# A change to a kernel

A Trainium2 kernel in raw Bass. Each change is traced through the code before it is run; then its result is given, and at the end why.

## The inputs

From the reference program:

~~~python
kernel_name = 'mk_adaln_d2_jaxref_r8_abd6d9'
~~~

The reference program's inputs, by name, type and shape:

~~~text
L0_attn_x: float32 [1, 1024, 256]
L0_attn_Wq: float32 [2048, 256]
L0_attn_Wk: float32 [512, 256]
L0_attn_Wv: float32 [512, 256]
L0_attn_Wo: float32 [256, 2048]
L0_attn_q_scale: float32 [128]
L0_attn_k_scale: float32 [128]
L0_ffn_w_gate: float32 [256, 64]
L0_ffn_w_shared_up: float32 [256, 128]
L0_ffn_w_shared_down: float32 [64, 256]
L0_ffn_w_up: float32 [64, 256, 64]
L0_ffn_w_down: float32 [64, 32, 256]
L0_c: float32 [1, 256]
L0_wmod: float32 [256, 1536]
L1_attn_log_A_diag: float32 [128]
L1_attn_B_mat: float32 [128, 256]
L1_attn_C_mat: float32 [256, 128]
L1_attn_D_vec: float32 [256]
L1_attn_ln_w: float32 [256]
L1_attn_ln_b: float32 [256]
L1_ffn_gate_weight: float32 [8, 256]
L1_ffn_gate_up_proj: float32 [8, 1024, 256]
L1_ffn_down_proj: float32 [8, 256, 512]
L1_c: float32 [1, 256]
L1_wmod: float32 [256, 1536]
~~~

## The kernel

This version passes the check below. Parts that the changes do not touch are left out, as marked.

~~~python
import concourse.bass as bass
from concourse import mybir
from contextlib import ExitStack
F32 = mybir.dt.float32
F32R = mybir.dt.float32r
BF16 = mybir.dt.bfloat16
I32 = mybir.dt.int32
U32 = mybir.dt.uint32
ALU = mybir.AluOpType
ACT = mybir.ActivationFunctionType
AX = mybir.AxisListType
P = 128
T, D = 1024, 256
NT = T // P
KC = D // P
# ... lines 16 to 18 left out
E1, H1, TOPK1 = 8, 512, 2
# ... lines 20 to 23 left out
PAIRS = TOPK1 * NT
SLOTS1 = P
NBE = 8
LEFT_OVER = 256
# ... lines 28 to 30 left out
NBL = (T // 2 * TOPK1 + LEFT_OVER + E1 * (SLOTS1 - 1)) // SLOTS1
NB1 = NBE + NBL
# ... lines 33 to 37 left out
EPS_LN = 1e-5
RSQRT_SEED = float(0x5F3759DF)
# ... lines 40 to 54 left out
UNITS = 2 * (1 + IT0)
NW = 7
NC0 = 4
SUMS = (0, 6)
# ... lines 59 to 153 left out
def program(nc, x_d, w_attn_d, w_out_d, qk_scale_d, gate0_d, ffn0_d, c_d, wmod_d, const_d,
            ssm_vec_d, bmat_d, cmat_d, lnwb_d, gate1_d, gate_up_d, down1_d, out_d, wt0_d, rows1_d, first_rows1_d, pairs1_d):
    ctx = ExitStack()
    def sem(name):
        return ctx.enter_context(nc.semaphore(name))
    def keep(name, shape, dt=F32):
        return ctx.enter_context(nc.sbuf_tensor(name, shape, dt))
    with ctx:
# ... lines 162 to 167 left out
        iota = keep("iota", [P, P])
        iota128 = keep("iota128", [P, NB1])
# ... lines 170 to 174 left out
        one = keep("one", [P, 1])
# ... lines 176 to 179 left out
        stat = keep("stat", [P, NT, 6])
        mv = keep("mv", [P, NT, 2])
        shift = keep("shift", [P, NT])
        rs_in = keep("rs_in", [P, NT * 5])
        rs_y = keep("rs_y", [P, NT * 5])
        rs_t = keep("rs_t", [P, NT * 5])
        def stage(*specs):
            with ExitStack() as s:
                return [s.enter_context(nc.sbuf_tensor(name, shape, dt)) for name, shape, dt in specs]
# ... lines 189 to 194 left out
        def weights(name, shape, dt=F32):
# ... lines 196 to 223 left out
        _, wmod, _, hT_a, _, xn_a, wmod1_t = stage(
# ... lines 225 to 228 left out
        HT = NT // 2
        xn_h = keep("xn_h", [P, HT, D])
# ... lines 231 to 233 left out
        sel = keep("sel", [P, HT, E0])
        eq = keep("eq", [P, HT, E0])
        ws = keep("ws", [P, HT, E0])
        wc = keep("wc", [P, HT, E0])
        sel_b = keep("sel_b", [P, NT, E0], BF16)
        top = keep("top", [P, NT, 8])
        topi = keep("topi", [P, NT, 8], U32)
        topf = keep("topf", [P, NT, 8])
# ... lines 242 to 256 stand in the diff
            ("fill", [P, E1, 4], F32), ("fill_key", [P, E1, 4], F32), ("picked", [P, E1, 4], F32),
            ("fill_top", [P, 8], F32), ("taken", [P, E1], F32),
            ("ends", [P, 4, E1], F32), ("count_i", [P, 2, E1], I32), ("pos_i", [P, 2, PAIRS], I32),
            ("in_block", [P, PAIRS], F32), ("block_at", [P, PAIRS], F32), ("block_end", [P, NBL, E1], F32),
# ... lines 261 to 267 stand in the diff
        wgate1 = keep("wgate1", [P, KC, E1])
        bT = keep("bT", [P, KC, NSTATE])
        cT = keep("cT", [P, D])
        hs = keep("hs", [P, T])
# ... lines 272 to 281 left out
        key1, sig1, place1, out1 = eights(key), eights(sig), eights(ws), eights(eq)
        ps = ctx.enter_context(nc.psum_tensor("ps", [P, 8, 512], F32))
        (setup_loaded, x_loaded, consts_ready, c_tanh, c_ready, mod_done, mod_ready, vec_step, ln_normed,
# ... lines 285 to 288 left out
         wo_scaled, y_added, kv_projected, key_sums, keys_copied, q_sums, r_spread, r_copied, o_normed) = [sem(n) for n in (
# ... lines 290 to 295 left out
        (gate_loaded, logits_done, logits_exp, shifted, sel_ready, counted, wc_ready,
         wc_transposed, wT_ready, wT_stored, w_ready, up_done, silu_done, gated, weighted,
         hid_hi_done, hid_lo_done, down_done, ssm_loaded, a_step, u_done, scanned, hc_done, z_ready,
         z_transposed, stored) = [sem(n) for n in (
# ... lines 300 to 303 left out
        w_raw_in = [sem(f"w_raw_in{b}") for b in range(NW)]
        wbc_in = [sem(f"wbc_in{b}") for b in range(NC0)]
        w_high = sem("w_high")
        xg_in = [sem(f"xg_in{b}") for b in range(NXG)]
        yo_out = [sem(f"yo_out{b}") for b in range(NYO)]
        y_in = [sem(f"y_in{b}") for b in range(4)]
        (w1_loaded, rows_stored, chosen_ready, counted1, map_ready, mapped, slots_ready, owners_ready, xg_transposed,
         xgT_ready, gate_done, value_done, fa1_done, hid1_done, hid_transposed, hidT_ready, expert_done,
         y_ready, y_summed) = [sem(n) for n in (
            "w1_loaded rows_stored chosen_ready counted1 map_ready mapped slots_ready owners_ready xg_transposed "
            "xgT_ready gate_done value_done fa1_done hid1_done hid_transposed hidT_ready expert_done "
            "y_ready y_summed").split()]
        w_scaled = sem("w_scaled")
        one_ready = sem("one_ready")
        first_mod_loaded = sem("first_mod_loaded")
        rest_mod_loaded = sem("rest_mod_loaded")
        mod1_loaded = sem("mod1_loaded")
        mod_copied = sem("mod_copied")
        banks_marked = sem("banks_marked")
# ... lines 323 to 328 stand in the diff
        x_rest_loaded = sem("x_rest_loaded")
        gates0_ready = sem("gates0_ready")
        cols_done = sem("cols_done")
        cols_copied = sem("cols_copied")
        sums_read = sem("sums_read")
        shift_ready = sem("shift_ready")
        rows_normed = sem("rows_normed")
        key_copied = sem("key_copied")
        x_kept = sem("x_kept")
        gates1_ready = sem("gates1_ready")
        x_shifted = sem("x_shifted")
        x_out = sem("x_out")
        def weighted_by(k):
            return 2 + k if k < IT0 else 3 + k
        def tiles_of(h):
            return range(4 * h, 4 * h + 4)
        block = ctx.enter_context(nc.Block())
        @block.sync
        def _(sp):
            sp.dma_start(ccol[:], c_d).then_inc(c_loaded, 16)
            sp.dma_start(wmod[:, :, 0:2 * D], wmod_d[:, 0, :, 0:2 * D]).then_inc(first_mod_loaded, 16)
            sp.dma_start(const[:], const_d).then_inc(setup_loaded, 16)
            sp.dma_start(wqkv_raw[:], w_attn_d[0]).then_inc(wqkv_raw_in, 16)
            sp.dma_start(qks[:], qk_scale_d).then_inc(scales_loaded, 16)
            sp.dma_start(wmod[:, :, 2 * D:], wmod_d[:, 0, :, 2 * D:]).then_inc(rest_mod_loaded, 16)
            sp.dma_start(wo_raw[:], w_out_d[0]).then_inc(wo_raw_in, 16)
            sp.dma_start(wmod1_t[:], wmod_d[:, 1, :, :]).then_inc(mod1_loaded, 16)
            for g in range(NG):
                if g < NG - 1:
                    sp.wait_ge(projected, g * NT + NT)
                    sp.dma_start(wqkv_raw[:], w_attn_d[g + 1]).then_inc(wqkv_raw_in, 16)
                if g > 0:
                    sp.wait_ge(wo_done, g * 4)
                    sp.dma_start(wo_raw[:], w_out_d[g]).then_inc(wo_raw_in, 16)
            def load_weights(u):
                if u >= NW:
                    sp.wait_ge(down_done, u - NW + 1)
                sp.dma_start(w_raw[:, u % NW, 1, :], ffn0_d[u % (1 + IT0)]).then_inc(w_raw_in[u % NW], 16)
            def load_gate_up(e):
                sp.dma_start(wgu[:, e, :], gate_up_d[:, e, :]).then_inc(w1_loaded, 16)
            rows0 = wt0_d.rearrange("(i e) t -> i e t", e=EPT0)
            combine_loads = [0]
            def load_combine(u):
# ... lines 372 to 374 left out
                if k >= NC0:
                    sp.wait_ge(weighted, weighted_by(k - NC0))
                sp.wait_ge(wT_stored, 16 * h + 16)
                sp.dma_start(wbc[:, k % NC0, :], rows0[i - 1][:, 512 * h:512 * h + 512].unsqueeze(1).to_broadcast(
                    [EPT0, H0, 512])).then_inc(wbc_in[k % NC0], 16)
            sp.wait_ge(scored, STEPS - PHASE)
            sp.wait_ge(square_sums, PHASES * 4)
            sp.wait_ge(key_sums, PHASES * 4)
            sp.dma_start(wgate[:], gate0_d).then_inc(gate_loaded, 16)
            for u in range(3):
                load_weights(u)
            sp.wait_ge(scored, STEPS)
            for u in range(3, 4):
                load_weights(u)
            sp.wait_ge(y_added, 4 * NG)
# ... lines 390 to 393 left out
            sp.dma_start(svec[:], ssm_vec_d).then_inc(ssm_loaded, 16)
            sp.dma_start(bT[:], bmat_d).then_inc(ssm_loaded, 16)
            sp.dma_start(cT[:], cmat_d).then_inc(ssm_loaded, 16)
            sp.dma_start(lnwb[:], lnwb_d.unsqueeze(0).to_broadcast([P, 2, D])).then_inc(ssm_loaded, 16)
            sp.dma_start(wgate1[:], gate1_d).then_inc(ssm_loaded, 16)
            for u in range(4, UNITS):
                if u + 3 >= NW and u + 3 < UNITS:
                    load_weights(u + 3)
                if u % (1 + IT0):
                    load_combine(u)
# ... lines 404 to 416 stand in the diff
            for hf in range(2):
                for k in range(TOPK1):
                    sp.dma_start(y_pair[k][:, 4 * hf:4 * hf + 4, :],
                                 pairs1[k, :, 4 * hf:4 * hf + 4, :]).then_inc(y_in[2 * hf + k], 16)
            out_rows = out_d.rearrange("(t p) d -> p t d", p=P)
            for hf in range(2):
                sp.wait_ge(x_out, hf + 1)
                sp.dma_start(out_rows[:, 4 * hf:4 * hf + 4, :], x[:, 4 * hf:4 * hf + 4, :]).then_inc(stored, 16)
            sp.wait_ge(stored, 32)
        @block.gpsimd
        def _(pool):
            nc.gpsimd.memset(one[:], 1.0).then_inc(one_ready, 1)
            pool.wait_ge(one_ready, 1)
            def split(raw, hi, lo, raw_in, value, high, high_value, ready):
# ... lines 431 to 435 left out
                nc.gpsimd.tensor_tensor(lo, raw, hi, ALU.subtract).then_inc(ready, 1)
            def outputs_low(m):
                pool.wait_ge(oT_hi_done, m + 1)
                nc.gpsimd.tensor_tensor(oT_lo[:, m % HPG, :], o_f[:], oT_hi[:, m % HPG, :],
                                        ALU.subtract).then_inc(oT_lo_done, 1)
# ... lines 441 to 452 left out
            def scale_down(u):
                b = u % NW
                pool.wait_ge(w_raw_in[b], 16 * (u // NW) + 16)
                nc.gpsimd.tensor_tensor(w_raw[:, b, 1, 4 * P:], w_raw[:, b, 1, 4 * P:], gates[:, 1, :],
                                        ALU.mult).then_inc(w_scaled, 1)
            def weights_low(u):
                b = u % NW
                pool.wait_ge(w_high, u + 1)
                nc.gpsimd.tensor_tensor(w_sp[:, b, 1, :], w_raw[:, b, 1, :], w_sp[:, b, 0, :],
                                        ALU.subtract).then_inc(w_ready, 1)
            def shifted_rows(h):
                pool.wait_ge(gates1_ready, 2)
                pool.wait_ge(x_kept, 2 * h + 2)
                nc.gpsimd.tensor_tensor(x_b[:, 4 * h:4 * h + 4, :], x[:, 4 * h:4 * h + 4, :],
                                        lnwb[:, 1:2, :].to_broadcast([P, HT, D]), ALU.add).then_inc(x_shifted, 1)
            pool.wait_ge(wqkv_high, 1)
            for cols in (slice(HPG * HD, QKV), slice(0, HPG * HD)):
                nc.gpsimd.tensor_tensor(wqkv_lo[:, :, cols], wqkv_raw[:, :, cols], wqkv_hi[:, :, cols],
                                        ALU.subtract).then_inc(wqkv_ready, 1)
# ... lines 472 to 535 left out
        def _(act):
# ... lines 537 to 548 left out
            nc.scalar.activation(iota[:], const[:, 3 * P:4 * P], ACT.Copy).then_inc(consts_ready, 1)
# ... lines 550 to 701 left out
            def gate_half(u):
# ... lines 703 to 705 left out
                nc.scalar.activation(fa[:, u % 2, :], ps[:, UPS[u % 2], :], ACT.Silu).then_inc(silu_done, 1)
            def gated_high(u):
                act.wait_ge(weighted, u + 1)
                if u >= 2:
                    act.wait_ge(down_done, u - 1)
                nc.scalar.activation(hid_hi[:, u % 2, :], fc[:, u % 2, :], ACT.Copy).then_inc(hid_hi_done, 1)
            for u in range(UNITS):
# ... lines 713 to 737 left out
                if u == 20:
                    act.wait_ge(x_kept, 2)
# ... lines 740 to 752 left out
            def chances(h):
                act.wait_ge(shifted, h + 1)
# ... lines 755 to 758 left out
            act.wait_ge(x_kept, 4)
            normalise_rows(5, (6, 7))
            act.wait_ge(logits_done, 3)
# ... lines 762 to 778 left out
            for b in range(NB1 + 1):
                if b < NB1:
                    act.wait_ge(gate_done, b + 1)
                    if b >= 2:
                        act.wait_ge(hid1_done, b - 1)
                    nc.scalar.activation(fa1[:, b % 2, :], ps[:, GATE1, :], ACT.Silu).then_inc(fa1_done, 1)
                if b > 0:
# ... lines 786 to 795 stand in the diff
                    chances(1)
# ... lines 797 to 805 stand in the diff
                                              ALU.mult, ALU.add))
            def cubic_step(tiles):
                v, y, t = (r[:, roots_of(tiles)] for r in (rs_in, rs_y, rs_t))
                link(nc.vector.tensor_tensor(t, y, y, ALU.mult))
                link(nc.vector.tensor_tensor(t, t, v, ALU.mult))
                link(nc.vector.scalar_tensor_tensor(t, t, -10.0 / 3.0, t, ALU.add, ALU.mult))
                link(nc.vector.scalar_tensor_tensor(y, t, 5.0, y, ALU.add, ALU.mult))
            def newton_step(tiles):
# ... lines 814 to 817 left out
            def of(tiles):
                return slice(tiles[0], tiles[-1] + 1)
# ... lines 820 to 824 left out
            def variances(tiles):
                for t in tiles:
                    ins = nc.vector.bn_aggr(mv[:, t, :], stat[:, t, :])
                link(ins)
                s = of(tiles)
                link(nc.vector.tensor_scalar(rs_in[:, roots_of(tiles)], mv[:, s, 1], EPS_LN, None, ALU.add))
                root_seed(roots_of(tiles), link)
            def roots_of(tiles):
                return slice(LNC + tiles[0], LNC + tiles[-1] + 1)
            def root_steps(tiles):
                cubic_step(tiles)
                newton_step(tiles)
            def shifts(tiles):
                s = of(tiles)
                nc.vector.scalar_tensor_tensor(shift[:, s], mv[:, s, 0], -1.0, rs_y[:, roots_of(tiles)], ALU.mult,
                                               ALU.mult).then_inc(shift_ready, 1)
            def normalise(src, dst, tiles):
                for t in tiles:
                    nc.vector.tensor_scalar(dst[:, t % dst.shape[1], :], src(t), mv[:, t, 0:1], rs_y[:, LNC + t:LNC + t + 1],
                                            ALU.subtract, ALU.mult).then_inc(ln_normed, 1)
# ... lines 845 to 850 left out
            def input_low(count, src, kc, s):
                dve.wait_ge(h_hi, count)
                nc.vector.tensor_tensor(hT_lo[:, kc, s], src, hT_hi[:, kc, s], ALU.subtract).then_inc(h_lo, 1)
# ... lines 854 to 860 left out
            nc.vector.tensor_copy(csb[:], csil[:].unsqueeze(2).to_broadcast([P, 4, P])).then_inc(c_ready, 1)
# ... lines 862 to 872 left out
            nc.vector.tensor_scalar(opc[:, 0, 0:4], ps[:, 0, 0:4], 1.0, None, ALU.add).then_inc(mod_ready, 1)
# ... lines 874 to 881 left out
            nc.vector.tensor_scalar(opc[:, 0, 4:8], ps[:, 2, 0:4], 1.0, None, ALU.add).then_inc(cols_copied, 1)
# ... lines 883 to 903 left out
            def row_bias(n):
# ... lines 905 to 909 left out
                nc.vector.reduce_max(mx[:, i:i + 1], ps[:, pair:pair + 2, :].rearrange("p b k -> p (b k)")[:, 0:w],
                                     AX.X).then_inc(row_max, 1)
# ... lines 912 to 916 left out
            def probs_low(index, detail, place):
# ... lines 918 to 922 left out
                nc.vector.tensor_tensor(pT_lo[dst],
                                        ps[:, ROTATING[place % 3], 0:nb * P].rearrange("p (j t) -> p j t", j=nb),
                                        pT_hi[dst], ALU.subtract).then_inc(pT_lo_done, 1)
            def keys_values(j, bank):
# ... lines 927 to 930 left out
                nc.vector.tensor_tensor(v_lo[:, j % 16, :], ps[:, bank, HD:2 * HD], v_hi[:, j % 16, :],
                                        ALU.subtract).then_inc(kv_copied, 1)
            def query_sums(j):
                dve.wait_ge(squares, j + 1)
                nc.vector.reduce_sum(rs_in[:, HPG * (j % 4):HPG * (j % 4) + HPG],
                                     sq[:].rearrange("p (h d) -> p h d", d=HD), AX.X).then_inc(square_sums, 1)
# ... lines 937 to 989 left out
            for n in range(FIRST, LAST):
# ... lines 991 to 1051 left out
                if n == 0:
                    dve.wait_ge(cols_done, 2)
                    nc.vector.tensor_copy(modc[:, 1, :], ps[:, 3, 0:8])
                    nc.vector.tensor_scalar(opc[:, 1, :], ps[:, 3, 0:8], 1.0, None, ALU.add).then_inc(cols_copied, 1)
# ... lines 1056 to 1065 left out
            def gate(u):
# ... lines 1067 to 1069 left out
                if u >= 2:
                    dve.wait_ge(hid_lo_done, u - 1)
                h, i = divmod(u, 1 + IT0)
                if i == 0:
                    nc.vector.tensor_tensor(fc[:, u % 2, :], fa[:, u % 2, :], value, ALU.mult).then_inc(weighted, 1)
                else:
                    k = IT0 * h + i - 1
                    nc.vector.tensor_tensor(value, fa[:, u % 2, :], value, ALU.mult).then_inc(gated, 1)
                    dve.wait_ge(gated, k + 1)
                    dve.wait_ge(wbc_in[k % NC0], 16 * (k // NC0) + 16)
                    nc.vector.tensor_tensor(fc[:, u % 2, :], value, wbc[:, k % NC0, :],
                                            ALU.mult).then_inc(weighted, 1)
            def gated_low(u):
                dve.wait_ge(hid_hi_done, u + 1)
                nc.vector.tensor_tensor(hid_lo[:, u % 2, :], fc[:, u % 2, :], hid_hi[:, u % 2, :],
                                        ALU.subtract).then_inc(hid_lo_done, 1)
            def xt(t):
# ... lines 1087 to 1092 left out
            def layer_out_stats(h):
                dve.wait_ge(down_done, (1 + IT0) * (h + 1))
                stats(sums_of(h), tiles_of(h)).then_inc(sums_read, 1)
                dve.wait_ge(sums_read, h + 1)
            def scan(h):
                dve.wait_ge(a_step, 2)
                dve.wait_ge(u_done, h + 1)
                nc.vector.tensor_tensor_scan(hs[:, h * 512:h * 512 + 512], a_disc[:].to_broadcast([P, 512]),
                                             ps[:, SUMS[h], :], 0.0 if h == 0 else hs[:, 511:512], ALU.mult,
                                             ALU.add).then_inc(scanned, 1)
                dve.wait_ge(scanned, h + 1)
            def state_rows(h):
                for mc in range(KC):
                    dve.wait_ge(hc_done, 2 * h + mc + 1)
                    nc.vector.scalar_tensor_tensor(zT[:, mc, :], hT_h[:, mc, :], opd[:, mc:mc + 1],
                                                   ps[:, SUMS[h] + 1 - mc, :], ALU.mult, ALU.add).then_inc(z_ready, 1)
            def state_stats(h):
                link(stats(sums_of(h), tiles_of(h), lambda t: dve.wait_ge(z_transposed, 2 * h + (t % 4) // 2 + 1)))
            def state_weighted(h):
                for t in tiles_of(h):
                    ins = nc.vector.scalar_tensor_tensor(xn_h[:, t % 4, :], sums_of(h)(t), mv[:, t, 0:1], lnwb[:, 0, :],
                                                         ALU.subtract, ALU.mult)
                link(ins)
            def state_added(h):
                dve.wait_ge(x_shifted, h + 1)
                for t in tiles_of(h):
# ... lines 1119 to 1124 stand in the diff
                    variances(tiles_of(1))
                    cubic_step(tiles_of(1))
                if u == 2:
                    newton_step(tiles_of(1))
                    shifts(tiles_of(1))
# ... lines 1130 to 1161 left out
                if u == 26:
                    variances(tiles_of(0))
                    root_steps(tiles_of(0))
                if u == 27:
                    state_weighted(0)
                if u == 28:
                    state_added(0)
                if u == 29:
                    link(stats(xt, tiles_of(0)))
                if u == 30:
# ... lines 1172 to 1189 stand in the diff
                link(nc.vector.tensor_tensor(key1[:, s, :], key1[:, s, :],
                                             rsm[:, 1, s].unsqueeze(2).to_broadcast(shape), ALU.mult))
                for t in tiles_of(h):
                    ins = nc.vector.max(top[:, t, :], key1[:, t, :])
                link(ins)
# ... lines 1195 to 1203 left out
                nc.vector.tensor_tensor(sel_b[:, s, 0:E1], chosen[:, s, 0, :], chosen[:, s, 1, :],
                                        ALU.add).then_inc(chosen_ready, 1)
                link(nc.vector.tensor_tensor(rsm[:, 2, s], top[:, s, 0], top[:, s, 1], ALU.add))
                link(nc.vector.reciprocal(rsm[:, 2, s], rsm[:, 2, s]))
                link(nc.vector.tensor_tensor(wpair[:, :, s], top[:, s, 0:TOPK1].rearrange("p t k -> p k t"),
                                             rsm[:, 2, s].unsqueeze(1).to_broadcast([P, TOPK1, HT]), ALU.mult))
            def earlier(tiles):
                return ps[:, ROUTE1, tiles[0] * E1:(tiles[-1] + 1) * E1].rearrange("p (t e) -> p t e", e=E1)
            def block_starts(sizes):
# ... lines 1213 to 1239 stand in the diff
                dve.wait_ge(counted1, 2)
                total = ps[:, ROUTE1, (NT + 1) * E1:(NT + 2) * E1]
                link(nc.vector.tensor_tensor(ends[:, 0, :], total, taken[:], ALU.subtract))
                link(nc.vector.tensor_scalar(count_i[:, 0, :], ends[:, 0, :], float(SLOTS1 - 1), None, ALU.add))
                link(nc.vector.tensor_scalar(count_i[:, 1, :], count_i[:, 0, :], SLOTS1 - 1, None, ALU.bitwise_and))
                link(nc.vector.tensor_tensor(ends[:, 0, :], count_i[:, 0, :], count_i[:, 1, :], ALU.subtract))
                block_starts(ends[:, 0, :])
                link(nc.vector.tensor_tensor(ends[:, 2, :], ends[:, 2, :], taken[:], ALU.subtract))
                tiles = range(NT)
                shape = [P, NT, E1]
                link(nc.vector.tensor_tensor(out1, earlier(tiles), taken[:].unsqueeze(1).to_broadcast(shape), ALU.is_lt))
                link(nc.vector.scalar_tensor_tensor(place1, out1, float(UNUSED), earlier(tiles), ALU.mult, ALU.add))
                link(nc.vector.tensor_tensor(place1, place1, ends[:, 2:3, :].to_broadcast(shape), ALU.add))
            def pair_places(nt):
                for k in range(TOPK1):
                    ins = nc.vector.tensor_tensor(placed[:, 0:nt, k, :], chosen[:, 0:nt, k, :], place1[:, 0:nt, :],
                                                  ALU.mult)
                link(ins)
                np_ = TOPK1 * nt
                link(nc.vector.reduce_sum(at_pair[:, 0:np_], placed[:, 0:nt, :, :].rearrange("p t k e -> p (t k) e"),
                                          AX.X))
                link(nc.vector.tensor_copy(pos_i[:, 0, 0:np_], at_pair[:, 0:np_]))
                link(nc.vector.tensor_scalar(pos_i[:, 1, 0:np_], pos_i[:, 0, 0:np_], SLOTS1 - 1, None,
                                             ALU.bitwise_and))
                link(nc.vector.tensor_copy(in_block[:, 0:np_], pos_i[:, 1, 0:np_]))
                link(nc.vector.tensor_tensor(block_at[:, 0:np_], at_pair[:, 0:np_], in_block[:, 0:np_], ALU.subtract))
            def pair_map(nt, nb):
                np_ = TOPK1 * nt
                link(nc.vector.tensor_tensor(block_eq[:, 0:np_, 0:nb],
                                             iota128[:, 0:nb].unsqueeze(1).to_broadcast([P, np_, nb]),
                                             block_at[:, 0:np_].unsqueeze(2).to_broadcast([P, np_, nb]), ALU.is_equal))
                nc.vector.tensor_scalar(block_hot[:, 0:np_, 0:nb], block_eq[:, 0:np_, 0:nb], row_id[:, 0:1], None,
                                        ALU.mult)
                for k in range(TOPK1):
                    pair_no = iota[:, 1 + k * NT:1 + k * NT + nt].unsqueeze(2).to_broadcast([P, nt, nb])
                    nc.vector.tensor_tensor(
                        block_hot[:, 0:np_, NBL:NBL + nb].rearrange("p (t k) n -> p t k n", k=TOPK1)[:, :, k, :],
                        block_eq[:, 0:np_, 0:nb].rearrange("p (t k) n -> p t k n", k=TOPK1)[:, :, k, :],
                        pair_no, ALU.mult)
                nc.vector.tensor_tensor(slot_hot[:, 0:np_, :], iota[:].unsqueeze(1).to_broadcast([P, np_, SLOTS1]),
                                        in_block[:, 0:np_].unsqueeze(2).to_broadcast([P, np_, SLOTS1]),
                                        ALU.is_equal).then_inc(map_ready, 1)
            def owners(nb, b0):
                link(nc.vector.tensor_tensor(block_end[:, 0:nb, :], ends[:, 1:2, :].to_broadcast([P, nb, E1]),
                                             iota128[:, 0:nb].unsqueeze(2).to_broadcast([P, nb, E1]), ALU.is_le))
                link(nc.vector.reduce_sum(owner[:, 0:nb], block_end[:, 0:nb, :], AX.X))
                nc.vector.tensor_scalar(owner_i[:, b0:b0 + nb], owner[:, 0:nb], float(E1 - 1), None,
                                        ALU.min).then_inc(owners_ready, 1)
            def slots(i, nb, b0):
                dve.wait_ge(mapped, i + 1)
                cd, hits = code[:, 0:nb], ps[:, ROUTE1, MAP_AT[i]:MAP_AT[i] + 2 * nb]
                link(nc.vector.tensor_copy(cd, hits[:, 0:nb]))
                link(nc.vector.scalar_tensor_tensor(cd, hits[:, nb:2 * nb], float(P), cd, ALU.mult, ALU.add))
                link(nc.vector.tensor_scalar(token_f[:, 0:nb], cd, float(T - P), None, ALU.add))
                nc.vector.tensor_scalar(token_i[:, b0:b0 + nb], token_f[:, 0:nb], (T // 2 if i == 0 else T) - 1, None,
                                        ALU.bitwise_and).then_inc(slots_ready, 1)
                link(nc.vector.tensor_scalar(empty[:, 0:nb], cd, 0.0, float(UNUSED), ALU.is_equal, ALU.mult))
                nc.vector.scalar_tensor_tensor(pair_i[:, b0:b0 + nb], cd, -float(P), empty[:, 0:nb], ALU.add,
                                               ALU.add).then_inc(places_ready, 1)
            def expert_hidden(b):
                dve.wait_ge(fa1_done, b + 1)
                dve.wait_ge(value_done, b + 1)
                if b >= 2:
                    dve.wait_ge(hid_transposed, b - 1)
                nc.vector.tensor_tensor(hid1[:, b % 2, :], fa1[:, b % 2, :], ps[:, VALUE1, :],
                                        ALU.mult).then_inc(hid1_done, 1)
            def expert_out(b):
                dve.wait_ge(expert_done, b + 1)
                if b >= NYO:
# ... lines 1309 to 1366 stand in the diff
                nc.tensor.matmul(out, w_hi_, m_hi, start=start, stop=False, skip_group_check=True)
                nc.tensor.matmul(out, w_hi_, m_lo, start=False, stop=False, skip_group_check=True)
                return nc.tensor.matmul(out, w_lo_, m_hi, start=False, stop=stop, skip_group_check=True)
            def transpose_input(hf):
                pe.wait_ge(ln_normed, 4 * hf + 4)
                for kc in range(KC):
                    for t in range(4):
                        ins = nc.tensor.transpose(ps[:, INPUT_BANKS[hf][kc], t * P:(t + 1) * P],
# ... lines 1375 to 1407 left out
            def bank_free(place):
# ... lines 1409 to 1423 left out
                elif kind == "rows":
                    pe.wait_ge(h_full, 4 + index + 1)
# ... lines 1426 to 1485 left out
            def router(gate, width, bank, col):
                for t in range(HT):
                    for kc in range(KC):
                        ins = nc.tensor.matmul(ps[:, bank, col + t * width:col + (t + 1) * width],
                                               hT_h[:, kc, t * P:(t + 1) * P], gate[:, kc, :], start=(kc == 0),
                                               stop=(kc == KC - 1), skip_group_check=True)
                ins.then_inc(logits_done, 1)
# ... lines 1493 to 1536 left out
            for n in range(FIRST, LAST):
# ... lines 1538 to 1561 left out
                for kind, index, detail, place in BANK_AT[n]:
                    bank = ROTATING[place % 3]
                    if kind == "kv":
# ... lines 1565 to 1569 left out
                        project(ps[:, bank, 0:2 * HD], index % NT, slice(HPG * HD, QKV)).then_inc(kv_projected, 1)
                    elif kind == "q":
# ... lines 1572 to 1574 left out
                        project(ps[:, bank, :], index % NT, slice(0, HPG * HD)).then_inc(projected, 1)
# ... lines 1576 to 1602 left out
                    elif kind == "route":
                        bank_free(place)
                        pe.wait_ge(gate_loaded, 16)
                        pe.wait_ge(h_full, 6)
# ... lines 1607 to 1616 left out
            def state_in(h):
                pe.wait_ge(h_full, 4 + (4 if h == 0 else 8) + 2)
# ... lines 1619 to 1627 left out
            def transpose_state(h):
                pe.wait_ge(z_ready, 2 * h + 2)
                for t in range(HT):
                    for mc in range(KC):
                        ins = nc.tensor.transpose(
                            ps[:, SUMS[h] + t // 2, (t % 2) * D + mc * P:(t % 2) * D + (mc + 1) * P],
                            zT[:, mc, t * P:(t + 1) * P], ident[:])
                    if t % 2:
                        ins.then_inc(z_transposed, 1)
# ... lines 1637 to 1639 left out
            for u in range(UNITS + 2):
# ... lines 1641 to 1653 left out
                if u == 8:
                    pe.wait_ge(h_full, 8)
# ... lines 1656 to 1663 left out
                if u == 22:
                    pe.wait_ge(rows_normed, 12)
                    pe.wait_ge(x_kept, 2)
# ... lines 1667 to 1676 left out
                if u == 33:
                    pe.wait_ge(h_full, 12)
# ... lines 1679 to 1681 left out
            def count_pairs(h):
                pe.wait_ge(chosen_ready, h + 1)
                for t in tiles_of(h):
                    for q in range(t + 1):
                        nc.tensor.matmul(ps[:, ROUTE1, t * E1:(t + 1) * E1], (before_b if q == t else ones_b)[:],
                                         sel_b[:, q, 0:E1], start=(q == 0), stop=(q == t), skip_group_check=True)
                last = 4 * h + 3
                for q in range(last + 1):
                    ins = nc.tensor.matmul(ps[:, ROUTE1, (NT + h) * E1:(NT + h + 1) * E1], ones_b[:], sel_b[:, q, 0:E1],
                                           start=(q == 0), stop=(q == last), skip_group_check=True)
                ins.then_inc(counted1, 1)
            def map_slots(i, nt, nb):
                pe.wait_ge(map_ready, i + 1)
                hits = ps[:, ROUTE1, MAP_AT[i]:MAP_AT[i] + 2 * nb].rearrange("p (a n) -> p a n", a=2)
                np_ = TOPK1 * nt
                for j in range(np_):
                    ins = nc.tensor.matmul(hits, slot_hot[:, j, :],
                                           block_hot[:, j, :].rearrange("p (a n) -> p a n", a=2)[:, :, 0:nb],
                                           start=(j == 0),
                                           stop=(j == np_ - 1), skip_group_check=True)
                ins.then_inc(mapped, 1)
            count_pairs(0)
            pe.wait_ge(rows_normed, 18)
# ... lines 1705 to 1714 stand in the diff
                    pe.wait_ge(xgT_ready, KC * b)
                for kc in range(KC):
                    ins = nc.tensor.transpose(ps[:, TOKENS1, kc * P:(kc + 1) * P], xg[:, b % NXG, kc * P:(kc + 1) * P],
                                              ident[:])
                ins.then_inc(xg_transposed, 1)
            def half_up(b, e, v, bank, ready):
                for kc in range(KC):
                    c = kc * 2 * H1 + v * H1
# ... lines 1723 to 1743 left out
            pe.wait_ge(w1_loaded, 16 * 2 * E1)
            tokens(0)
            before = None
            for b in range(NB1 + 1):
                if b < NB1:
                    if b == NBE:
                        pe.wait_ge(owners_ready, 2)
                    e = pe.value_load(owner_i[0:1, b:b + 1], min_val=0, max_val=E1 - 1)
# ... lines 1752 to 1763 stand in the diff
                if b < NB1:
# ... lines 1765 to 1779 stand in the diff
           L1_attn_log_A_diag, L1_attn_B_mat, L1_attn_C_mat, L1_attn_D_vec, L1_attn_ln_w, L1_attn_ln_b,
           L1_ffn_gate_weight, L1_ffn_gate_up_proj, L1_ffn_down_proj, L1_c, L1_wmod):
    import numpy as np
    import concourse.bacc as bacc
# ... lines 1784 to 1811 left out
    ins = {
        "x": a(L0_attn_x).reshape(T, D),
        "w_attn": np.stack(w_attn), "w_out": np.stack(w_out),
        "qk_scale": np.stack([a(L0_attn_q_scale), a(L0_attn_k_scale)], axis=1),
        "gate0": k_on_partitions(a(L0_ffn_w_gate)), "ffn0": np.stack(ffn0),
        "c": np.concatenate([a(L0_c).reshape(KC, P).T, a(L1_c).reshape(KC, P).T], axis=1),
# ... lines 1818 to 1825 left out
    ins = {k: np.ascontiguousarray(v) for k, v in ins.items()}
# ... lines 1827 to 1836 left out
~~~

## The check

Each version is built for the chip and then run in the instruction-level simulator with its race detector on. The run must end, and the outputs must be finite and agree with the reference within bounds. A version can fail by a data race, a semaphore race, a deadlock, NaN or inf, wrong values, a read of memory that it has not written, or a refusal by the build. The simulator fills memory that was never written with NaN and refuses most reads of bytes that still belong to an earlier tile. The race detector takes semaphore waits and drains, with what follows from them, as order. Queue order serves between TensorE's matmuls and transposes, except in the row-tile case below; on another engine it does not order a compute instruction's write after an earlier compute instruction's read, whatever the distance. It also counts as data races, when nothing orders them, two engines on one PSUM bank and 32-partition quadrant, reads included; two matmuls from different row tiles of one tiling mode into one bank and quadrant; and two Pool instructions in which different Q7 cores both read or both write the same 16 partitions, the cores being counted from each operand's start partition. A wait on an engine's compute instruction covers its earlier compute instructions. Most reads of SBUF or PSUM bytes last written under another tensor's name are refused, padding included.

## Change 1, to the kernel above

~~~diff
--- before.py
+++ after.py
@@ -242,15 +242,15 @@
         rsm = keep("rsm", [P, 4, NT])
         wgate = keep("wgate", [P, KC, E0])
         wT = keep("wT", [E0, 512])
-        w_sp, wbc, _, fa, _, fc, hid_hi, _, hid_lo = stage(
-            ("w_sp", [P, NW, 2, 6 * P], F32R), ("wbc", [P, NC0, 512], F32), ("fifth_expert", [P, 8 * 256], F32),
-            ("fa", [P, 2, 512], F32), ("beside_fa", [P, 2, 512], F32), ("fc", [P, 2, 512], F32),
-            ("hid_hi", [P, 2, 512], F32R), ("eighth_expert", [P, 8 * 256], F32), ("hid_lo", [P, 2, 512], F32R))
+        w_sp, wbc, fa, _, _, _, fc, hid_hi, hid_lo = stage(
+            ("w_sp", [P, NW, 2, 6 * P], F32R), ("wbc", [P, NC0, 512], F32), ("fa", [P, 2, 512], F32),
+            ("beside_expert", [P, 2 * 256], F32), ("last_expert", [P, 8 * 256], F32), ("beside_fa", [P, 2, 512], F32),
+            ("fc", [P, 2, 512], F32), ("hid_hi", [P, 2, 512], F32R), ("hid_lo", [P, 2, 512], F32R))
         (w_raw,) = stage(("w_raw", [P, NW, 2, 6 * P], F32))
-        _, wgu = stage(("below_wgu", [P, 18 * 256], F32), ("wgu", [P, E1, KC * 2 * H1], F32))
-        (fa1, hid1, slot_hot, block_hot, block_eq, chosen, placed, at_pair, fill, fill_key, picked, fill_top, taken,
+        (wgu, fa1, hid1, slot_hot, block_hot, block_eq, chosen, placed, at_pair, fill, fill_key, picked, fill_top, taken,
          ends, count_i, pos_i, in_block, block_at, block_end, owner, code, token_f, empty, token_i, pair_i, owner_i,
          wpair) = stage(
+            ("wgu", [P, E1, KC * 2 * H1], F32),
             ("fa1", [P, 2, H1], F32), ("hid1", [P, 2, H1], F32), ("slot_hot", [P, PAIRS, SLOTS1], BF16),
             ("block_hot", [P, PAIRS, 2 * NBL], BF16), ("block_eq", [P, PAIRS, NBL], F32),
             ("chosen", [P, NT, TOPK1, E1], F32), ("placed", [P, NT, TOPK1, E1], F32), ("at_pair", [P, PAIRS], F32),
@@ -261,7 +261,7 @@
             ("owner", [P, NBL], F32), ("code", [P, NBL], F32), ("token_f", [P, NBL], I32), ("empty", [P, NBL], F32),
             ("token_i", [P, NB1], I32), ("pair_i", [P, NB1], I32), ("owner_i", [P, NB1], I32),
             ("wpair", [P, TOPK1, NT], F32))
-        _, *y_pair = stage(("below_y", [P, 18 * 256], F32), ("y_first", [P, NT, D], F32), ("y_second", [P, NT, D], F32))
+        y_pair = stage(("y_first", [P, NT, D], F32), ("y_second", [P, NT, D], F32))
         keep("under_layers", [P, 88 * 256])
         xn_r = keep("xn_r", [P, NT, D])
         wdn = keep("wdn", [P, E1, H1 // P, D])
@@ -323,6 +323,7 @@
         x_in_sum = sem("x_in_sum")
         gate_up_done = sem("gate_up_done")
         places_ready = sem("places_ready")
+        norm_step = sem("norm_step")
         first_rows_stored = sem("first_rows_stored")
         c_loaded = sem("c_loaded")
         scales_loaded = sem("scales_loaded")
@@ -404,13 +405,17 @@
                 if 6 <= u < 6 + 3 * E1 and u % 3 == 0:
                     e = (u - 6) // 3
                     sp.dma_start(wdn[:, e, :, :], down1_d[:, e, :, :]).then_inc(w1_loaded, 16)
-                if u in (28, 30):
-                    load_gate_up({28: 4, 30: 7}[u])
+                if u == 28:
+                    load_gate_up(7)
+            for e in range(3):
+                sp.wait_ge(down_done, UNITS - 4 + e)
+                load_gate_up(e)
             sp.wait_ge(weighted, UNITS)
+            load_gate_up(5)
+            load_gate_up(6)
+            sp.wait_ge(down_done, UNITS)
             load_gate_up(3)
-            sp.wait_ge(down_done, UNITS)
-            for e in (0, 1, 2, 5, 6):
-                load_gate_up(e)
+            load_gate_up(4)
             for b in range(NYO):
                 sp.wait_ge(yo_out[b], 16 * len(range(b, NB1, NYO)))
             pairs1 = pairs1_d.rearrange("(k t p) d -> k p t d", k=TOPK1, p=P)
@@ -786,10 +791,10 @@
                     hidden_in(b - 1)
                 if b + 1 < NB1:
                     tokens_in(b + 1)
-                if b == 1:
+                if b == 2:
                     normalise_rows(6, (6, 7), last=True)
                     store_rows(1, 20)
-                if b == 2:
+                if b == 3:
                     act.wait_ge(z_ready, 4)
                     for kc in range(KC):
                         modulate(5, 1, 4, kc, SUMS[1] + kc)
@@ -797,9 +802,11 @@
         @block.vector
         def _(dve):
             steps = [0]
-            def link(ins):
+            def link(ins, meanwhile=None):
                 steps[0] += 1
                 ins.then_inc(vec_step, 1)
+                if meanwhile is not None:
+                    input_norm(meanwhile)
                 dve.wait_ge(vec_step, steps[0])
             def root_seed(s, link_):
                 link_(nc.vector.tensor_scalar(rs_y[:, s].bitcast(I32), rs_in[:, s].bitcast(I32), -0.5, RSQRT_SEED,
@@ -1119,6 +1126,14 @@
                     ins = nc.vector.scalar_tensor_tensor(x[:, t, :], xn_h[:, t % 4, :], rs_y[:, LNC + t:LNC + t + 1], x_b[:, t, :],
                                                          ALU.mult, ALU.add)
                 link(ins)
+            def route_shift(h, bank):
+                s = slice(4 * h, 4 * h + 4)
+                shape = [P, HT, E1]
+                dve.wait_ge(logits_done, 3 + h)
+                lg = ps[:, bank, 0:HT * E1].rearrange("p (t e) -> p t e", t=HT)
+                link(nc.vector.reduce_max(rsm[:, 0, s], lg, AX.X))
+                nc.vector.tensor_tensor(sig1[:, s, :], lg, rsm[:, 0, s].unsqueeze(2).to_broadcast(shape),
+                                        ALU.subtract).then_inc(shifted, 1)
             for u in range(UNITS):
                 gate(u)
                 if u == 1:
@@ -1172,18 +1187,15 @@
                     variances(tiles_of(0))
                     root_steps(tiles_of(0))
                     shifts(tiles_of(0))
+                if u == UNITS - 1:
+                    route_shift(0, SUMS[0])
                 gated_low(u)
                 if u == 0:
                     dve.wait_ge(y_added, 4 * NG)
                     link(stats(xt, tiles_of(1)))
-            def route(h, bank):
+            def route(h):
                 s = slice(4 * h, 4 * h + 4)
                 shape = [P, HT, E1]
-                dve.wait_ge(logits_done, 3 + h)
-                lg = ps[:, bank, 0:HT * E1].rearrange("p (t e) -> p t e", t=HT)
-                link(nc.vector.reduce_max(rsm[:, 0, s], lg, AX.X))
-                nc.vector.tensor_tensor(sig1[:, s, :], lg, rsm[:, 0, s].unsqueeze(2).to_broadcast(shape),
-                                        ALU.subtract).then_inc(shifted, 1)
                 dve.wait_ge(logits_exp, 3 + h)
                 link(nc.vector.reduce_sum(rsm[:, 1, s], key1[:, s, :], AX.X))
                 link(nc.vector.reciprocal(rsm[:, 1, s], rsm[:, 1, s]))
@@ -1213,27 +1225,56 @@
                 link(nc.vector.tensor_tensor_scan(ends[:, 1, :], one[:].to_broadcast([P, E1]), sizes, 0.0, ALU.mult,
                                                   ALU.add))
                 link(nc.vector.tensor_tensor(ends[:, 2, :], ends[:, 1, :], sizes, ALU.subtract))
+            def input_norm(k):
+                tiles = tiles_of(1)
+                r = roots_of(tiles)
+                v, y, t = rs_in[:, r], rs_y[:, r], rs_t[:, r]
+                if k:
+                    dve.wait_ge(norm_step, k)
+                if k == 0:
+                    ins = nc.vector.tensor_scalar(v, mv[:, of(tiles), 1], EPS_LN, None, ALU.add)
+                elif k == 1:
+                    ins = nc.vector.tensor_scalar(y.bitcast(I32), v.bitcast(I32), -0.5, RSQRT_SEED, ALU.mult, ALU.add)
+                elif k in (2, 6):
+                    ins = nc.vector.tensor_tensor(t, y, y, ALU.mult)
+                elif k == 3:
+                    ins = nc.vector.tensor_tensor(t, t, v, ALU.mult)
+                elif k == 4:
+                    ins = nc.vector.scalar_tensor_tensor(t, t, -10.0 / 3.0, t, ALU.add, ALU.mult)
+                elif k == 5:
+                    ins = nc.vector.scalar_tensor_tensor(y, t, 5.0, y, ALU.add, ALU.mult)
+                elif k == 7:
+                    ins = nc.vector.scalar_tensor_tensor(t, t, -27.0 / 1024.0, v, ALU.mult, ALU.mult)
+                elif k == 8:
+                    ins = nc.vector.scalar_tensor_tensor(y, t, 9.0 / 16.0, y, ALU.add, ALU.mult)
+                ins.then_inc(norm_step, 1)
             def early_blocks():
                 dve.wait_ge(counted1, 1)
                 total = ps[:, ROUTE1, NT * E1:(NT + 1) * E1]
                 steps4 = [P, E1, 4]
                 link(nc.vector.tensor_tensor(fill[:], total.unsqueeze(2).to_broadcast(steps4),
-                                             iota128[:, 0:4].unsqueeze(1).to_broadcast(steps4), ALU.subtract))
-                link(nc.vector.tensor_scalar(fill[:], fill[:], 0.0, float(SLOTS1), ALU.max, ALU.min))
+                                             iota128[:, 0:4].unsqueeze(1).to_broadcast(steps4), ALU.subtract), 0)
+                link(nc.vector.tensor_scalar(fill[:], fill[:], 0.0, float(SLOTS1), ALU.max, ALU.min), 1)
                 flat = fill[:].rearrange("p e q -> p (e q)")
                 flat_key = fill_key[:].rearrange("p e q -> p (e q)")
-                link(nc.vector.scalar_tensor_tensor(flat_key, flat, 32.0, iota[:, 0:4 * E1], ALU.mult, ALU.subtract))
-                link(nc.vector.max(fill_top[:], flat_key))
+                link(nc.vector.scalar_tensor_tensor(flat_key, flat, 32.0, iota[:, 0:4 * E1], ALU.mult, ALU.subtract), 2)
+                link(nc.vector.max(fill_top[:], flat_key), 3)
                 link(nc.vector.tensor_scalar(picked[:], fill_key[:], fill_top[:, 7:8], float(SLOTS1), ALU.is_ge,
-                                             ALU.mult))
-                link(nc.vector.reduce_sum(ends[:, 0, :], picked[:], AX.X))
-                link(nc.vector.scalar_tensor_tensor(fill[:], picked[:], 1.0 / SLOTS1, fill[:], ALU.mult, ALU.mult))
-                link(nc.vector.reduce_sum(taken[:], fill[:], AX.X))
-                block_starts(ends[:, 0, :])
+                                             ALU.mult), 4)
+                link(nc.vector.reduce_sum(ends[:, 0, :], picked[:], AX.X), 5)
+                link(nc.vector.scalar_tensor_tensor(fill[:], picked[:], 1.0 / SLOTS1, fill[:], ALU.mult, ALU.mult), 6)
+                link(nc.vector.reduce_sum(taken[:], fill[:], AX.X), 7)
+                link(nc.vector.tensor_tensor_scan(ends[:, 1, :], one[:].to_broadcast([P, E1]), ends[:, 0, :], 0.0,
+                                                  ALU.mult, ALU.add), 8)
+                link(nc.vector.tensor_tensor(ends[:, 2, :], ends[:, 1, :], ends[:, 0, :], ALU.subtract))
+                dve.wait_ge(norm_step, 9)
+                shifts(tiles_of(1))
                 tiles = tiles_of(0)
                 shape = [P, HT, E1]
                 out, place = out1[:, 0:HT, :], place1[:, 0:HT, :]
                 link(nc.vector.tensor_tensor(out, earlier(tiles), taken[:].unsqueeze(1).to_broadcast(shape), ALU.is_ge))
+                dve.wait_ge(x_kept, 3)
+                normalise(xt, xn_h, (4, 5))
                 link(nc.vector.scalar_tensor_tensor(place, out, float(UNUSED), earlier(tiles), ALU.mult, ALU.add))
                 link(nc.vector.tensor_tensor(place, place, ends[:, 2:3, :].to_broadcast(shape), ALU.add))
             def late_blocks():
@@ -1309,58 +1350,51 @@
                     dve.wait_ge(yo_out[b % NYO], 16 * (b // NYO))
                 nc.vector.tensor_tensor(yo[:, b % NYO, :], ps[:, DOWN1, 0:D], gates[:, 3, :],
                                         ALU.mult).then_inc(y_ready, 1)
-            dve.wait_ge(hid_lo_done, UNITS)
             dve.wait_ge(down_done, UNITS - 3)
-            route(0, SUMS[0])
+            route(0)
             layer_out_stats(1)
-            variances(tiles_of(1))
-            root_steps(tiles_of(1))
-            shifts(tiles_of(1))
-            dve.wait_ge(x_kept, 3)
-            normalise(xt, xn_h, (4, 5))
+            for t in tiles_of(1):
+                ins = nc.vector.bn_aggr(mv[:, t, :], stat[:, t, :])
+            link(ins)
             early_blocks()
             pair_places(HT)
             pair_map(HT, NBE)
             owners(NBE, 0)
+            slots(0, NBE, 0)
             scan(1)
-            slots(0, NBE, 0)
             state_rows(1)
             state_stats(1)
+            expert_hidden(0)
             variances(tiles_of(1))
             root_steps(tiles_of(1))
             state_weighted(1)
-            expert_hidden(0)
             state_added(1)
+            expert_hidden(1)
+            expert_out(0)
             link(stats(xt, tiles_of(1)))
             variances(tiles_of(1))
             root_steps(tiles_of(1))
             shifts(tiles_of(1))
             normalise(xt, xn_r, (4, 5))
-            for b in range(1, NB1):
+            expert_hidden(2)
+            expert_out(1)
+            expert_hidden(3)
+            route_shift(1, SUMS[1])
+            route(1)
+            expert_out(2)
+            late_blocks()
+            expert_hidden(4)
+            pair_places(NT)
+            expert_out(3)
+            pair_map(NT, NBL)
+            expert_hidden(5)
+            owners(NBL, NBE)
+            expert_out(4)
+            slots(1, NBL, NBE)
+            for b in range(6, NB1):
                 expert_hidden(b)
-                if b == 5:
-                    expert_out(b - 1)
-                    slots(1, NBL, NBE)
-                else:
-                    expert_out(b - 1)
-                if b == 2:
-                    route(1, SUMS[1])
-                if b == 3:
-                    late_blocks()
-                    pair_places(NT)
-                if b == 4:
-                    pair_map(NT, NBL)
-                    owners(NBL, NBE)
+                expert_out(b - 1)
             expert_out(NB1 - 1)
-            for hf in range(2):
-                for k in range(TOPK1):
-                    dve.wait_ge(y_in[2 * hf + k], 16)
-                    if k:
-                        dve.wait_ge(y_summed, hf + 1)
-                    for t in range(4 * hf, 4 * hf + 4):
-                        ins = nc.vector.scalar_tensor_tensor(x[:, t, :], y_pair[k][:, t, :], wpair[:, k, t:t + 1],
-                                                             x[:, t, :], ALU.mult, ALU.add)
-                    ins.then_inc(x_out if k else y_summed, 1)
         @block.tensor
         def _(pe):
             def three(out, w_hi_, w_lo_, m_hi, m_lo, start, stop):
@@ -1705,10 +1739,9 @@
             pe.wait_ge(ln_normed, NT + 2)
             pe.wait_ge(x_kept, 4)
             both_rows(xn_h, 0, 1)
+            map_slots(0, HT, NBE)
             state_in(1)
-            map_slots(0, HT, NBE)
             state_out(1)
-            transpose_state(1)
             def tokens(b):
                 pe.wait_ge(xg_in[b % NXG], 16 * (b // NXG + 1))
                 if b >= 1:
@@ -1752,12 +1785,18 @@
                     pe.wait_ge(xgT_ready, KC * (b + 1))
                     if b >= 1:
                         pe.wait_ge(fa1_done, b)
+                    if b == 6:
+                        map_slots(1, NT, NBL)
                     half_up(b, e, 0, GATE1, gate_done)
+                if b == 0:
+                    transpose_state(1)
                 if b > 0:
                     hidden(b - 1)
                 if b + 1 < NB1:
                     tokens(b + 1)
-                if b == 2:
+                if b == 4:
+                    count_pairs(1)
+                if b == 3:
                     pe.wait_ge(rows_normed, 20)
                     pe.wait_ge(ln_normed, NT + 4)
                     both_rows(xn_r, 4, 1)
@@ -1765,15 +1804,11 @@
                     if b >= 1:
                         pe.wait_ge(hid1_done, b)
                     half_up(b, e, 1, VALUE1, value_done)
+                if b == 3:
+                    pe.wait_ge(h_full, 16)
+                    router(wgate1, E1, SUMS[1], 0)
                 if b > 0:
                     down1(b - 1, before)
-                if b == 2:
-                    pe.wait_ge(h_full, 16)
-                    router(wgate1, E1, SUMS[1], 0)
-                if b == 3:
-                    count_pairs(1)
-                if b == 5:
-                    map_slots(1, NT, NBL)
                 before = e
 def kernel(L0_attn_x, L0_attn_Wq, L0_attn_Wk, L0_attn_Wv, L0_attn_Wo, L0_attn_q_scale, L0_attn_k_scale,
            L0_ffn_w_gate, L0_ffn_w_shared_up, L0_ffn_w_shared_down, L0_ffn_w_up, L0_ffn_w_down, L0_c, L0_wmod,
~~~

### Trace

1. The hunks, in order.
- Stage hunk: the overlay of `w_sp, wbc, fa, fc, hid_hi, hid_lo` is changed: the unnamed tensors between them differ, and the six keep their order. `below_wgu` goes, so `wgu` starts at the stage base with `fa1, hid1, slot_hot...` behind it.
- `y_pair` loses `below_y`.
- Semaphore `norm_step` is added.
- SP: the order of `load_gate_up` changes, with new `down_done` waits.
- ACT: `normalise_rows(6, ...)` moves from b == 1 to b == 2, and the modulation from b == 2 to b == 3.
- DVE: `link` gets `meanwhile`; `route_shift` is split from `route`; `input_norm` is interleaved in `early_blocks`.
- DVE tail: reordered, and ten lines after `expert_out(NB1 - 1)` are removed. They touch `y_in`, `y_summed`, `x_out`, `x`, `y_pair` and `wpair`.
- PE: `map_slots`, `transpose_state`, `both_rows`, `router` and `count_pairs` move between trips.

2. Overlay offsets in KiB, from the stage base: `w_sp` 7·2·768·4 = 42, so 0–42; `wbc` 42–50; `fa` 50–54; `beside_expert` 54–56; `last_expert` 56–64; `beside_fa` 64–68; `fc` 68–72; `hid_hi` 72–76; `hid_lo` 76–80. Each expert of `wgu` takes 2048·4 = 8 KiB, so expert e is 8e to 8e+8. Expert 7 is exactly `last_expert`, so its early load at u == 28 touches nothing live.

3. Are the other expert loads safe? The printed `if u == 33` in the PE loop is consistent with UNITS = 34, though the definition of `IT0` is left out. Slots of `w_sp` are 6 KiB, and units 27 to 33 take slots 6, 0, 1, 2, 3, 4, 5.
- Expert 0 (0–8) covers slots 0 and 1, units 28 and 29; `down_done >= 30` covers both.
- Expert 1 (8–16) reaches unit 30, with wait 31. Expert 2 (16–24) reaches unit 31, with wait 32.
- Experts 3 and 4 reach unit 33 and follow `sp.wait_ge(down_done, UNITS)`.
- Expert 5 (40–48) covers slot 6 and `wbc`; expert 6 (48–56) covers `wbc` and `fa`. Both follow `weighted` 34.

The loads are 7, 0, 1, 2, 5, 6, 3, 4: eight, and with eight of `wdn` they meet `16 * 2 * E1`.

4. Do the smaller tensors meet live bytes? `fa1` is 64–68, which is free. `hid1` is over `fc` and `slot_hot` over `hid_hi`; both are first written after `layer_out_stats(1)`, whose `down_done` wait is 34. At 76 KiB come `block_hot` 16·34·2 = 1088 bytes and `block_eq` 1088 bytes (NBL = 2296 // 128 = 17). Then `chosen` is at 2176–2688 bytes into `hid_lo`, inside half 1, which unit 33 uses.

`route(0)` reads `chosen` for `sel_b` before `layer_out_stats(1)`, after only `down_done >= 31`. Its writes, probably in lines 1195 to 1203, are left out. They may run while PE still reads `hid_lo` half 1 for unit 33. `logits_exp` 3 might order them through ACT, but the place of `chances(0)` is left out. This stays possible, not shown.

5. `input_norm`: step k waits `norm_step >= k`, then issues one instruction with an increment, for k = 0 to 8. Nine calls stand in `early_blocks`, and `dve.wait_ge(norm_step, 9)` precedes `shifts`. Step 0 reads `mv` after `link(ins)` on the `bn_aggr` writes. Steps 0 to 8 write only `rs_in`, `rs_y` and `rs_t`, while the host links write `fill`, `fill_key`, `fill_top`, `picked`, `ends` and `taken`. The bytes are disjoint, and the waits close the chain.

6. `route_shift(0, SUMS[0])` runs at the last u before `gated_low`. It waits `logits_done` 3, from the router near PE trip 33, which does not depend on the low half of unit 33 if `down` lags by the two trips of `range(UNITS + 2)`. The exact place is left out. `shifted` still gets one increment per half.

7. PE against DVE in the expert loop. At b = 0, `transpose_state(1)` waits `z_ready` 4, from `state_rows(1)`, which precedes `expert_hidden(0)`. At b = 3 the router precedes `down1(2)`, and DVE calls `route_shift(1)` after `expert_hidden(3)`, whose `value_done` 4 comes earlier in that trip. At b = 4 `count_pairs(1)` needs `chosen_ready` 2; `route(1)` needs only the router and the ACT exponent. At b = 6 `map_slots(1)` needs `map_ready` 2: `pair_map` follows `expert_out(3)`, whose `down1(3)` ended trip 4. `slots(1)` comes before trip 7 asks for `tokens(8)`. On the last trip, b = 25, PE runs `down1(24)` and DVE `expert_out(24)`. No cycle shows here.

8. The removed tail. Before, DVE ended with `dve.wait_ge(y_in[2 * hf + k], 16)`, the multiply-add into `x`, and `ins.then_inc(x_out if k else y_summed, 1)`. Is it placed anywhere else? The hunk header gives 51 new lines; counting from the `yo_out` context line to `def three` gives 51, with `expert_out(NB1 - 1)` followed directly by `@block.tensor`. No added line in any hunk names `x_out`, `y_summed` or `y_in`.

9. Does anything still wait for it? SP is unchanged here: `sp.wait_ge(x_out, hf + 1)` before each output store. With hf = 0 it needs `x_out >= 1`, with hf = 1 it needs 2. The removed code gave exactly two increments, one per hf at k = 1. Another increment in an unseen line would have let the earlier version store a half before its sum was complete, and that version passes. So `x_out` stays 0. SP loads the four `y_pair` halves, then waits for ever at hf = 0; neither output store is issued, and `stored` never reaches 32.

10. Weighing. The missing `x_out` increment is met on every schedule: SP stops at its first output wait and the run cannot end. The overlap of `chosen` with `hid_lo` half 1 could be reported earlier as a race, but its order hangs on left-out ACT lines. The certain fault ranks first, so a hang is the forecast. The rest of the change is a working reordering, so this is not a stub.

Verdict before the run: it deadlocks (chance of passing: 2 in 100).

### Result

The version failed with a data race.

~~~text
RaceCondition: Single-core race (core 0)
WRITE(chosen) without proper synchronization with prior op READ(hid_lo) which is PE instruction #3903, but this WRITE is only synchronized with PE instructions through #3888.
Prior Instruction I-10809 :  PE Matmult out=[dt.float32@ps_set+3072:[[4096, 128], [1, 256]]] in=[dt.float32r@w_sp_set+8192:[[10752, 128], [1, 256]], dt.float32r@hid_lo_set+512:[[1024, 128], [1, 128]]] start_tensor_calc=False stop_tensor_calc=False tile_size=(128, 128) tile_position=(0, 0) 
Current Instruction I-5298 : DVE TensorTensor wait:S[vec_step]>=115 out=[dt.float32@chosen_set:[[128, 128], [16, 4], [1, 8]]] in=[dt.float32@iota_set:[[128, 128], [0, 4], [1, 8]], dt.float32@topf_set:[[64, 128], [8, 4], [0, 8]]] op=AluOpType.is_equal 
~~~

## Trying a fix

Step 4 found this: DVE I-5298 writes `chosen` over `hid_lo_set+512`, half 1, which PE #3903 still reads for unit 33; DVE was ordered only through #3888. A `down_done` wait must precede that write. Step 9's missing `x_out` tail needs restoring too.

~~~diff
--- before.py
+++ after.py
@@ -1205,4 +1205,5 @@
                     ins = nc.vector.max(top[:, t, :], key1[:, t, :])
                 link(ins)
+                dve.wait_ge(down_done, UNITS)
                 for t in tiles_of(h):
                     ins = nc.vector.max_index(topi[:, t, :], top[:, t, :], key1[:, t, :])
@@ -1396,4 +1397,13 @@
                 expert_out(b - 1)
             expert_out(NB1 - 1)
+            for hf in range(2):
+                for k in range(TOPK1):
+                    dve.wait_ge(y_in[2 * hf + k], 16)
+                    if k:
+                        dve.wait_ge(y_summed, hf + 1)
+                    for t in range(4 * hf, 4 * hf + 4):
+                        ins = nc.vector.scalar_tensor_tensor(x[:, t, :], y_pair[k][:, t, :], wpair[:, k, t:t + 1],
+                                                             x[:, t, :], ALU.mult, ALU.add)
+                    ins.then_inc(x_out if k else y_summed, 1)
         @block.tensor
         def _(pe):
~~~

The last `down_done` increment follows PE's final `hid_lo` read, so the new wait orders `chosen` behind it; unit 33 needs nothing from `route(0)`, and `layer_out_stats(1)` already takes that count. The restored tail gives `x_out` both increments and SP can store. No tensor grows. The remaining risk is another race in the reordered expert loop or PSUM banks, hidden so far and resting on left-out lines. Chance of passing: 80 in 100.

The patched version passed the check.

The pass confirms the race is gone and the restored tail runs to the end; the patched version was not run on a chip. The wait cures the fault. It gives up the overlap of the last `down` units with the rest of `route(0)`. Its place guesses that the left-out lines after the maximum hold the `chosen` writes. `UNITS` in the wait before `route(0)` would serve too. The tail hunk was not tested alone.

## Why change 1 failed

The deciding rule is the checker's: only waits and drains, with what follows from them, order two engines. The Trainium skill's page "Trainium Architecture — The Big Picture" says likewise that engines are independent without a semaphore. Before the change, `fa1` and the small tensors behind it had a stage of their own, from the stage base, with `wgu` set above them by `below_wgu`. `chosen` then began 12 KiB and 2176 bytes above the base, in slot 2 of `w_sp`, whose last user is unit 30, so `down_done` 31 before `route(0)` was enough. The change put these tensors behind `wgu`, which moved `chosen` onto half 1 of `hid_lo`, and kept that wait. A chip is exposed too: the write can spoil an operand of a matmul still pending.

The trace in hindsight. Step 4 found the bytes and the two accesses, then left the race as "possible, not shown" because `logits_exp` 3 "might order them through ACT". Printed lines weaken that: `route_shift(0, SUMS[0])` waits `logits_done` 3 before `gated_low(33)`, so the router must precede the matmul that reads the new `hid_lo` half. The chain through the router thus cannot cover that read. Only a further wait could, on ACT or in the left-out lines of `route`, and the message shows that DVE was ordered only through #3888.

Step 10 then ranked the hang first, and its claim that the rest of the change is a working reordering is false: the race lies in the moved tensors. Steps 8 and 9 are right that the tail is missing, and SP's `sp.wait_ge(x_out, hf + 1)` would have no increment; that hang was not run, and the patched version restores the lines. Step 1 miscounts them as ten: there are nine. But the hang lies at the end of the program, while `route(0)` comes long before it, so an unordered write there is reported first.

To carry over. When a change reorders tensors that overlay live buffers, compute each small tensor's byte range and compare the wait before its first write with the last reader of those bytes. A producer's wait for an earlier unit, here 31 of 34, does not cover the later one.
